# A change to a kernel

A Trainium2 kernel in raw Bass. Each change is traced through the code before it is run; then its result is given, and at the end why.

## The inputs

From the reference program:

~~~python
kernel_name = 'mk_adj_preln_d1_adj_512_03c6d8'
_drawn_inputs = setup_inputs
def setup_inputs(seed: int = 0):
    np.random.seed(seed)
    _w = jnp.asarray
    def _rec_inputs():
        import jax
        import jax.numpy as jnp
        _gk = jax.random.key(seed)
        x = 7.34e-05 + 1 * jax.random.normal(jax.random.fold_in(_gk, 1), (16, 1024, 512), jnp.float32)
        _w = (1.0 + jnp.arange(1024, dtype=jnp.float32)) ** -0.5
        _w = _w / _w.mean()
        _pij = jnp.clip(0.015625 * _w[:, None] * _w[None, :], 0.0, 1.0)
        _a = jax.random.uniform(jax.random.fold_in(_gk, 2), (1024, 1024)) < _pij
        _a = jnp.logical_or(_a, jnp.swapaxes(_a, -1, -2))
        _a = jnp.logical_or(_a, jnp.eye(1024, dtype=bool))
        _af = _a.astype(jnp.float32)
        adj = _af
        return x, adj
    x, adj = _rec_inputs()
    def _L0_gnn_setup():
        import jax, jax.numpy as jnp
        import numpy as np
        B, N, D, H = (16, 1025, 512, 8)
        LN_EPS = 1e-05
        def _make_mask(key, n):
            n_proto = n - 1
            adj = jax.random.bernoulli(key, 0.03, (n_proto, n_proto)).astype(jnp.float32)
            adj = jnp.clip(adj + adj.T + jnp.eye(n_proto, dtype=jnp.float32), 0.0, 1.0)
            mask = jnp.zeros((n, n), dtype=jnp.float32)
            mask = mask.at[0, :].set(1.0).at[:, 0].set(1.0)
            mask = mask.at[1:, 1:].set(adj)
            return mask
        key = jax.random.key(seed)
        ks = jax.random.split(key, 7)
        s = 1.0 / np.sqrt(D)
        return {'x': jax.random.normal(ks[0], (B, N, D), dtype=jnp.float32), 'w_qkv': jax.random.uniform(ks[1], (D, 3 * D), dtype=jnp.float32, minval=-s, maxval=s), 'w_proj': jax.random.uniform(ks[2], (D, D), dtype=jnp.float32, minval=-s, maxval=s), 'b_proj': jnp.zeros((D,), dtype=jnp.float32), 'ln_gamma': jnp.ones((D,), dtype=jnp.float32), 'ln_beta': jnp.zeros((D,), dtype=jnp.float32), 'attn_mask': _make_mask(ks[3], N)}
    _L0_gnn_all = _L0_gnn_setup()
    _L0_gnn_in = {k: v for k, v in _L0_gnn_all.items() if k in ('w_qkv', 'w_proj', 'b_proj', 'ln_gamma', 'ln_beta', )}
    del _L0_gnn_all
    return {
        "x": x,
        "adj": adj,
        "L0_gnn_w_qkv": _L0_gnn_in["w_qkv"],
        "L0_gnn_w_proj": _L0_gnn_in["w_proj"],
        "L0_gnn_b_proj": _L0_gnn_in["b_proj"],
        "L0_gnn_ln_gamma": _L0_gnn_in["ln_gamma"],
        "L0_gnn_ln_beta": _L0_gnn_in["ln_beta"],
    }
def setup_inputs(seed=0):
    import zlib
    import numpy as np
    out = dict(_drawn_inputs(seed))
    spreads = {'L0_gnn_b_proj': (0.0, 0.1), 'L0_gnn_ln_gamma': (1.0, 0.2), 'L0_gnn_ln_beta': (0.0, 0.1)}
    factors = {}
    for name, (base, spread) in spreads.items():
        noise = np.random.default_rng([zlib.crc32(name.encode()), seed]).standard_normal(out[name].shape)
        drawn = base * np.exp(spread * noise) if base else spread * noise
        out[name] = jnp.asarray(drawn.astype(out[name].dtype))
    for name, factor in factors.items():
        out[name] = (out[name] * factor).astype(out[name].dtype)
    return out
~~~

## The kernel

This version passes the check below. Parts that the changes do not touch are left out, as marked.

~~~python
from contextlib import ExitStack
import numpy as np
import concourse.bass as bass
from concourse import mybir
P = 128
B, N, D = 16, 1024, 512
HEADS = 8
HD = D // HEADS
TILES = N // P
KT = D // P
PAIRS = HEADS // 2
CHUNKS = TILES // 2
SLOTS = PAIRS * TILES
HALF = N // 2
RING = 4
F32 = mybir.dt.float32
F16 = mybir.dt.float16
BF16 = mybir.dt.bfloat16
I32 = mybir.dt.int32
ALU = mybir.AluOpType
ACT = mybir.ActivationFunctionType
AX_X = mybir.AxisListType.X
RMAX = bass.bass_isa.ReduceOp.max
EPS = 1e-5
ATT_LOG2_SCALE = 3
assert 4**ATT_LOG2_SCALE == HD
MASKED = -(2.0 ** 126)
HUGE = 3e38
# ... lines 29 to 31 left out
OUT_OF_PSUM = 2.0 ** (ATT_LOG2 - H_SCALE_LOG2)
P_SCALE = 2.0 ** 14
MANT = 23
SLOT = (
# ... lines 36 to 43 left out
)
assert len(SLOT) == SLOTS
FIRST = (
    (("qk", 0, 3), 0), (("v", 0, 1), 0), (("v", 0, 2), 0), (("v", 0, 3), 0), (("qk", 1, 0), 0),
    (("qk", 1, 1), 0), (("qk", 1, 2), 0), (("qk", 1, 3), 0), None, None, None,
)
HT_AT = {20 + t: t for t in range(TILES)}
STATS_AT = {12 + t: t for t in range(TILES)}
LOAD_AT = {22: (0, 0), 23: (1, 0), 24: (2, 0), 25: (3, 0), 2: (4, -1), 4: (5, -1), 5: (6, -1), 7: (7, -1)}
STORE_AT = {1: 0, 2: 1, 3: 2, 5: 3, 7: 4, 9: 5, 11: 6, 13: 7}
def unit_at(s, first, last):
    if first and s < len(FIRST):
        return FIRST[s]
    unit, of = SLOT[s]
    if last and (of > 0 or of == 0 and unit[0] == "proj"):
        return None
    return unit, of
def unit_before(s, first, last):
    if s:
        return unit_at(s - 1, first, last)
    if first:
        return None
    unit, of = SLOT[SLOTS - 1]
    return unit, of - 1
def build(nc, x, adj, w_qkv, w_proj, b_proj, gamma, beta, out):
    x_tiles = x.rearrange("b (t p) d -> (b t) p d", p=P)
    out_tiles = out.rearrange("b (t p) d -> (b t) p d", p=P)
    with ExitStack() as ctx:
        def sb(name, shape, dt):
            return ctx.enter_context(nc.sbuf_tensor(name, shape, dt))
        def psum(name, shape, dt):
            return ctx.enter_context(nc.psum_tensor(name, shape, dt))
        def sem(name):
            return ctx.enter_context(nc.semaphore(name))
# ... lines 78 to 82 left out
        bias_b = sb("bias_b", [P, D], F32)
        gamma_b = sb("gamma_b", [P, D], F32)
        beta_b = sb("beta_b", [P, D], F32)
        ident = sb("ident", [P, P], F32)
# ... lines 87 to 90 left out
        k_hi = sb("k_hi", [P, 2, N], F16)
        k_lo = sb("k_lo", [P, 2, N], F16)
        v = sb("v", [P, 2, 2, TILES, 2 * P], F16)
        probs_even = sb("probs_even", [P, 2, N], F32)
        pt = sb("pt", [P, 2, 2, 2, TILES, 2 * P], F16)
        ot_hi = sb("ot_hi", [P, PAIRS, N], F16)
        ot_lo = sb("ot_lo", [P, PAIRS, N], F16)
        xt = sb("xt", [P, RING, D], F32)
        o_t = sb("o_t", [P, 2, D], F32)
        norm_t = sb("norm_t", [P, D], F32)
        neg_max = sb("neg_max", [P, 2], F32)
        row_sum = sb("row_sum", [P, RING, 2], F32)
        inv_sum = sb("inv_sum", [P, 2, 2, 2], F32)
        inv_b = sb("inv_b", [P, 2, 2 * P], F32)
        o_f = sb("o_f", [P, 2, 2 * P], F32)
        x_st = sb("x_st", [P, 2, 6], F32)
        x_mv = sb("x_mv", [P, 2, 2], F32)
        x_aff = sb("x_aff", [P, 2, 4], F32)
        o_st = sb("o_st", [P, 2, 6], F32)
        o_mv = sb("o_mv", [P, 2, 2], F32)
        o_aff = sb("o_aff", [P, 2, 2], F32)
        minus_half = sb("minus_half", [P, 1], F32)
        minus_one = sb("minus_one", [P, 1], F32)
        eps = sb("eps", [P, 1], F32)
        w_stage = sb("w_stage", [P, KT, 3 * D], F32)
        x_next = w_stage[:].rearrange("p k n -> p (k n)")[:, 0:TILES * D].rearrange("p (t n) -> p t n", t=TILES)
        probs = (probs_even[:], w_stage[:].rearrange("p k n -> p (k n)")[:, TILES * D:].rearrange("p (h n) -> p h n", h=2))
        wo_stage = v[:, 1].rearrange("p e t n -> p (e t n)").bitcast(F32).rearrange("p (k n) -> p k n", k=KT)
# ... lines 119 to 132 left out
        inv_rows = nc.dram_tensor("inv_rows", (2, 2, 2 * P), F32).ap()
# ... lines 134 to 153 left out
        w_top_ready = sem("w_top_ready")
        w_max_ready = sem("w_max_ready")
        scale_ready = sem("scale_ready")
        w_high = sem("w_high")
        w_ready = sem("w_ready")
        mask_ready = sem("mask_ready")
        scores_ready = sem("scores_ready")
        masked = sem("masked")
        exp_ready = sem("exp_ready")
        inverted = sem("inverted")
        inv_out = sem("inv_out")
        inv_back = sem("inv_back")
        transposed = sem("transposed")
        pt_high = sem("pt_high")
        pt_ready = sem("pt_ready")
        heads_ready = sem("heads_ready")
        o_scaled = sem("o_scaled")
        ot_high = sem("ot_high")
        ot_ready = sem("ot_ready")
        done = {k: sem(f"{k}_done") for k in ("ht", "qk", "v", "proj")}
        high = {k: sem(f"{k}_high") for k in ("ht", "qk", "v")}
# ... lines 175 to 188 left out
        x_plus_o = sem("x_plus_o")
        o_gamma = sem("o_gamma")
        out_ready = sem("out_ready")
        carried = sem("carried")
        block = ctx.enter_context(nc.Block())
        def count(unit, b):
            if unit[0] in ("proj", "ht"):
                return b * TILES + unit[1] + 1
            if unit[0] == "qk":
                return (b * PAIRS + unit[1]) * 4 + unit[2] + 1
            return (b * 2 + unit[1]) * 4 + unit[2] + 1
        def since(eng, signal, n):
            if isinstance(n, int) and n <= 0:
                return
            eng.wait_ge(signal, n)
        def carry_wait():
            nc.vector.sem_inc(carried, 1)
        def ln_tile(t, first):
            return xt[:, t % RING, :] if first else x_next[:, t, :]
        def res_load(b, t):
            return 2 * (b + 1) + t // RING + 1
        def stores(b, t):
            return 2 * b + t // RING + 1
        def run(batch):
            for b in range(B):
                batch(b, b == 0, b == B - 1)
        @block.sync
        def _(sp):
            def load_x_next(b, half):
                tiles = slice(half * TILES // 2, (half + 1) * TILES // 2)
                x_rows = x[b].rearrange("(t p) d -> p t d", p=P)
                sp.dma_start(x_next[:, tiles, :], x_rows[:, tiles, :]).then_inc(x_next_loaded[half], 16)
            def load_res(b, t):
                r = t % RING
                if t >= RING:
                    sp.wait_ge(out_stored[r], 16 * stores(b, t - RING))
                elif isinstance(b, int) and b == 0:
                    sp.wait_ge(done["ht"], t + RING + 1)
                else:
                    sp.wait_ge(out_stored[r], 16 * stores(b - 1, t + RING))
                sp.dma_start(xt[:, r, :], x_tiles[b * TILES + t]).then_inc(x_loaded[r], 16)
            def store(b, t):
                r = t % RING
                sp.wait_ge(out_ready, b * TILES + t + 1)
                sp.dma_start(out_tiles[b * TILES + t], xt[:, r, :]).then_inc(out_stored[r], 16)
            def turn_sums(n):
                sp.wait_ge(inverted, n + 1)
                since(sp, inv_back, 32 * (n - 1))
                with nc.allow_non_contiguous_dma("one element for each row"):
                    sp.dma_start(inv_rows[n % 2].rearrange("h (s p) -> p (h s)", p=P),
                                 inv_sum[:, n % 2].rearrange("p h s -> p (h s)")).then_inc(inv_out, 16)
            def spread_sums(n):
                sp.wait_ge(inv_out, 16 * (n + 1))
                since(sp, o_scaled, n - 1)
                for h in range(2):
                    sp.dma_start(inv_b[h * HD:(h + 1) * HD, n % 2, :],
                                 inv_rows[n % 2, h:h + 1, :].broadcast_to([HD, 2 * P])).then_inc(inv_back, 16)
            def batch(b, first, last):
                if first:
                    sp.wait_ge(w_ready, KT)
                for s in range(SLOTS):
                    if s in STORE_AT and not first:
                        store(b - 1, STORE_AT[s])
                    if s in LOAD_AT:
                        t, of = LOAD_AT[s]
                        if not (first and of < 0 or last and of == 0):
                            load_res(b + of, t)
                    if s == 2:
                        if not first:
                            sp.wait_ge(done["ht"], count(("ht", TILES - 1), b))
                        for half in range(2):
                            load_x_next(b if last else b + 1, half)
                    n = (b * SLOTS + s) // 2 - 1
                    if n >= 0:
                        if s % 2 == 0:
                            turn_sums(n)
                        else:
                            spread_sums(n)
            for t in range(RING):
                sp.dma_start(xt[:, t, :], x_tiles[t]).then_inc(x_loaded[t], 16)
            w_rows = w_qkv.rearrange("(k p) n -> k p n", p=P)
            for k in range(KT):
                sp.dma_start(w_stage[:, k, :], w_rows[k]).then_inc(w_loaded[k], 16)
            for t in range(RING, TILES):
                sp.wait_ge(done["ht"], t - RING + 1)
                sp.dma_start(xt[:, t % RING, :], x_tiles[t]).then_inc(x_loaded[t % RING], 16)
            adj_rows = adj.rearrange("(t p) n -> p t n", p=P)
            for half in range(2):
                tiles = slice(half * TILES // 2, (half + 1) * TILES // 2)
                sp.dma_start(adj_stage[:, tiles, :], adj_rows[:, tiles, :]).then_inc(adj_loaded[half], 16)
            sp.dma_start(wo_stage, w_proj.rearrange("(k p) n -> p k n", p=P)).then_inc(w_out_loaded, 16)
            for row, tile, signal in ((b_proj, bias_b, bias_loaded), (gamma, gamma_b, gamma_loaded),
                                      (beta, beta_b, beta_loaded)):
                sp.dma_start(tile[:], row.rearrange("(a n) -> a n", a=1).broadcast_to([P, D])).then_inc(signal, 16)
            run(batch)
            turn_sums(B * SLOTS // 2 - 1)
            spread_sums(B * SLOTS // 2 - 1)
            for t in range(TILES):
                sp.wait_ge(out_ready, (B - 1) * TILES + t + 1)
                sp.dma_start(out_tiles[(B - 1) * TILES + t], x_next[:, t, :]).then_inc(out_stored[t % RING], 16)
            for r in range(RING):
                sp.wait_ge(out_stored[r], 16 * stores(B - 1, RING + r))
        @block.tensor
        def _(pe):
            def scores(b, s):
                w, j = s // TILES, s % TILES
                a, rows = w % 2, slice(j * P, (j + 1) * P)
                if j == 0:
                    pe.wait_ge(read["qk"], (b * PAIRS + w) * 4 + 3)
                if j == TILES // 2:
                    pe.wait_ge(read["qk"], (b * PAIRS + w) * 4 + 4)
                since(pe, exp_ready, 2 * (b * SLOTS + s))
                for n in range(2):
                    keys = slice(n * HALF, (n + 1) * HALF)
                    for i, (q, k) in enumerate(((q_lo, k_hi), (q_hi, k_lo), (q_hi, k_hi))):
                        for h in range(2):
                            part = slice(h * HD, (h + 1) * HD)
                            last = nc.tensor.matmul(ps_s[:, h, keys], q[part, a, rows], k[part, a, keys],
                                                    start=(i == 0), stop=(i == 2))
                last.then_inc(scores_ready, 1)
            def transposes(g, h):
                m = 2 * g + h
                pe.wait_ge(exp_ready, m + 1)
                for half in range(2):
                    since(pe, pt_ready, 2 * m - 1 + half)
                    for i in range(4):
                        t = half * 4 + i
                        last = nc.tensor.transpose(ps_t[:, half, i, :], probs[g % 2][:, h, t * P:(t + 1) * P], ident[:])
                    last.then_inc(transposed, 1)
            def values(b, w, c, part):
                n = (b * PAIRS + w) * CHUNKS + c
                if part == 0:
                    pe.wait_ge(pt_ready, 8 * (n + 1))
                    since(pe, o_scaled, n)
                if c == 0 and w % 2 == 0:
                    pe.wait_ge(read["v"], (b * 2 + w // 2) * 4 + 2 * part + 2)
# ... lines 325 to 333 left out
            def values_of(b, s, first):
                part = (s + 1) % 2
                n = s // 2 - 2 if part else (s - 3) // 2
                if n >= 0:
                    values(b, n // CHUNKS, n % CHUNKS, part)
                elif not first:
                    values(b - 1, PAIRS - 1, CHUNKS + n, part)
            def split_matmuls(dst, stationary, moving, tiles):
                for k in tiles:
                    for sa, mo in ((0, 1), (1, 0), (0, 0)):
                        last = nc.tensor.matmul(dst, stationary(k, sa), moving(k, mo), start=(k == 0 and mo == 1),
                                                stop=(k == KT - 1 and sa == mo))
                return last
# ... lines 347 to 376 left out
            def h_transposes(b, t, tile, bank):
                pe.wait_ge(h_ready, b * TILES + t + 1)
                for k in range(KT):
                    last = nc.tensor.transpose(bank[:, k * P:(k + 1) * P], tile[:, k * P:(k + 1) * P], ident[:])
                last.then_inc(done["ht"], 1)
            def batch(b, first, last):
                before = (("v", 0, 0), 0) if first else (SLOT[SLOTS - 1][0], b - 1)
                for s in range(SLOTS):
                    g = b * SLOTS + s
                    behind = s > 0 or not first
                    here = unit_at(s, first, last)
                    if first and s == SLOTS - 2:
                        pe.wait_ge(w_ready, KT + 1)
                    scores(b, s)
                    if behind:
                        transposes(g - 1, 0)
                    if here:
                        do(here[0], 0, 1, b + here[1], before, ps_f[:])
                    if behind:
                        transposes(g - 1, 1)
                    values_of(b, s, first)
                    if here:
                        before = (here[0], b + here[1])
                    if s in HT_AT and not last:
                        t = HT_AT[s]
                        pe.wait_ge(read[before[0][0]], count(*before))
                        h_transposes(b + 1, t, x_next[:, t, :], ps_f[:])
                        before = (("ht", t), b + 1)
            pe.wait_ge(ident_ready, 1)
            for t in range(TILES):
                if t >= len(spare):
                    pe.wait_ge(read["ht"], t - len(spare) + 1)
                h_transposes(0, t, xt[:, t % RING, :], spare[t % len(spare)])
            for k in range(KT):
                pe.wait_ge(w_ready, k + 1)
# ... lines 412 to 416 left out
            for h in range(2):
                transposes(B * SLOTS - 1, h)
            values(B - 1, PAIRS - 1, CHUNKS - 2, 1)
            for part in range(2):
                values(B - 1, PAIRS - 1, CHUNKS - 1, part)
            for t in range(TILES):
                n = t - len(spare)
                before = (("proj", n), B - 1) if n >= 0 else None
                do(("proj", t), 0, 1, B - 1, before, spare[t % len(spare)])
        @block.vector
        def _(dve):
            def invert_sums(n):
                dve.wait_ge(exp_ready, 4 * n + 4)
                since(dve, inv_out, 16 * (n - 1))
                nc.vector.reciprocal(inv_sum[:, n % 2].rearrange("p h s -> p s h"),
                                     row_sum[:, 2 * n % RING:2 * n % RING + 2, :]).then_inc(inverted, 1)
            def low_transposed(g, h, j, chunk):
                c, col = j // 2 % 2, j % 2 * P
                for half in range(2):
                    tiles = slice(half * 4, half * 4 + 4)
                    dve.wait_ge(pt_high, 2 * (2 * g + h) + half + 1)
                    nc.vector.scalar_tensor_tensor(
                        out=pt[:, c, 1, h, tiles, col:col + P], in0=ps_t[:, half, :, :], scalar=P_SCALE,
                        in1=pt[:, c, 0, h, tiles, col:col + P], op0=ALU.mult, op1=ALU.subtract).then_inc(pt_ready, 1)
            def mask_and_max(g, h, j, first_window):
                if first_window and h == 0:
                    dve.wait_ge(mask_ready, j + 1)
                dve.wait_ge(scores_ready, g + 1)
                carry_wait()
                nc.vector.tensor_tensor_reduce(ps_s[:, h, :], ps_s[:, h, :], mask[:, j, :], score_scale[:],
                                               HUGE, ALU.add, ALU.min, neg_max[:, h:h + 1]).then_inc(masked, 1)
            def scale_heads(n):
                dve.wait_ge(heads_ready, n + 1)
                dve.wait_ge(inv_back, 32 * (n + 1))
                since(dve, ot_ready, n - 1)
                nc.vector.scalar_tensor_tensor(out=o_f[:, n % 2, :], in0=ps_o[:], scalar=1.0 / P_SCALE,
                                               in1=inv_b[:, n % 2, :], op0=ALU.mult,
                                               op1=ALU.mult).then_inc(o_scaled, 1)
            def low_ht(b, t, bank):
                dve.wait_ge(high["ht"], b * TILES + t + 1)
                rows = slice(t * P, (t + 1) * P)
                nc.vector.scalar_tensor_tensor(
                    out=ht_lo[:, :, rows], in0=bank.rearrange("p (k n) -> p k n", k=KT),
                    scalar=2.0 ** H_SCALE_LOG2, in1=ht_hi[:, :, rows], op0=ALU.mult,
                    op1=ALU.subtract).then_inc(read["ht"], 1)
            def take(unit, b, bank):
                kind, n = unit[0], count(unit, b)
                dve.wait_ge(done[kind], n)
                if kind == "proj":
                    t = unit[1]
                    dve.wait_ge(x_plus_o, n)
                    nc.vector.scalar_tensor_tensor(
                        out=o_t[:, t % 2, :], in0=bank, scalar=proj_scale[:].bitcast(F32), in1=bias_b[:],
                        op0=ALU.mult, op1=ALU.add).then_inc(read[kind], 1)
                elif kind == "qk":
                    _, pair, i = unit
                    to, of = (q_lo, q_hi) if i % 2 else (k_lo, k_hi)
                    rows = slice(i // 2 * HALF, (i // 2 + 1) * HALF)
                    dve.wait_ge(high[kind], n)
                    nc.vector.scalar_tensor_tensor(
                        out=to[:, pair % 2, rows], in0=bank, scalar=OUT_OF_PSUM,
                        in1=of[:, pair % 2, rows], op0=ALU.mult, op1=ALU.subtract).then_inc(read[kind], 1)
                else:
                    _, half, i = unit
                    dve.wait_ge(high[kind], n)
                    tiles = slice(2 * i, 2 * i + 2)
                    nc.vector.scalar_tensor_tensor(
                        out=v[:, half, 1, tiles, :], in0=bank.rearrange("p (e n) -> p e n", e=2), scalar=OUT_OF_PSUM,
                        in1=v[:, half, 0, tiles, :], op0=ALU.mult, op1=ALU.subtract).then_inc(read[kind], 1)
            def o_statistics(t, n):
                dve.wait_ge(read["proj"], n)
                nc.vector.bn_stats(o_st[:, t % 2, :], o_t[:, t % 2, :]).then_inc(o_stats, 1)
                dve.wait_ge(o_stats, n)
                carry_wait()
                nc.vector.bn_aggr(o_mv[:, t % 2, :], o_st[:, t % 2, :]).then_inc(o_moments, 1)
            def standardise(b, t):
                n = b * TILES + t + 1
                dve.wait_ge(o_dev, n)
                since(dve, out_ready, n - 1)
                nc.vector.tensor_scalar(norm_t[:], o_t[:, t % 2, :], o_mv[:, t % 2, 0:1], o_aff[:, t % 2, 1:2],
                                        ALU.subtract, ALU.mult).then_inc(o_normed, 1)
            def x_statistics(b, t):
                n = b * TILES + t + 1
                first = isinstance(b, int) and b == 0
                if first:
                    dve.wait_ge(x_loaded[t % RING], 16 * (t // RING + 1))
                else:
                    dve.wait_ge(x_next_loaded[t // (TILES // 2)], 16 * b)
                since(dve, x_affine, n - 2)
                nc.vector.bn_stats(x_st[:, t % 2, :], ln_tile(t, first)).then_inc(x_stats, 1)
                dve.wait_ge(x_stats, n)
                carry_wait()
                nc.vector.bn_aggr(x_mv[:, t % 2, :], x_st[:, t % 2, :]).then_inc(x_moments, 1)
            def batch(b, first, last):
                for s in range(SLOTS):
                    g = b * SLOTS + s
                    here, prior = unit_at(s, first, last), unit_before(s, first, last)
                    behind = s > 0 or not first
                    j, chunk = (s - 1) % TILES, b * (SLOTS // 2) + (s - 1) // 2
                    if s % 2 and g >= 5:
                        scale_heads((g - 5) // 2)
                    mask_and_max(g, 0, s % TILES, first and s < TILES)
                    mask_and_max(g, 1, s % TILES, first and s < TILES)
                    if behind:
                        low_transposed(g - 1, 0, j, chunk)
                    if here:
                        take(here[0], b + here[1], ps_f[:])
                    if here and here[0][0] == "proj":
                        o_statistics(here[0][1], count(here[0], b + here[1]))
                    if prior and prior[0][0] == "proj":
                        standardise(b + prior[1], prior[0][1])
                    if s in STATS_AT and not last:
                        x_statistics(b + 1, STATS_AT[s])
                    if s % 2 == 0 and g >= 2:
                        invert_sums(g // 2 - 1)
                    if behind:
                        low_transposed(g - 1, 1, j, chunk)
                    if s in HT_AT and not last:
                        low_ht(b + 1, HT_AT[s], ps_f[:])
                    if first and s == 1:
                        largest_w_proj()
                        nc.vector.sem_inc(w_top_ready, 1)
                    if first and s == 4:
                        scale(1)
                    if first and s == 7:
                        low_w_proj()
            steps = [0]
            def prep(instruction):
                instruction.then_inc(w_prep, 1)
                steps[0] += 1
                dve.wait_ge(w_prep, steps[0])
            def largest_w_proj():
                dve.wait_ge(w_out_loaded, 16)
                prep(nc.vector.tensor_scalar(w_abs, wo_stage.rearrange("p k n -> p (k n)").bitcast(I32), 0x7FFFFFFF,
                                             None, ALU.bitwise_and))
                prep(nc.vector.tensor_reduce(w_top[:, 1:2], w_abs.bitcast(F32), AX_X, ALU.max))
            def scale(matrix):
                a = slice(matrix, matrix + 1)
                dve.wait_ge(w_max_ready, matrix + 1)
                prep(nc.vector.tensor_scalar(top_bits[:, a], w_all[:, a].bitcast(I32), 0x7F800000, None,
                                             ALU.bitwise_and))
                prep(nc.vector.tensor_scalar(clamped_bits[:, a], top_bits[:, a], float(80 << MANT), None, ALU.max))
                nc.vector.tensor_scalar(w_scale[:, a], clamped_bits[:, a], -1.0, float((254 + W_TOP_LOG2) << MANT),
                                        ALU.mult, ALU.add).then_inc(scale_ready, 1)
                dve.wait_ge(scale_ready, matrix + 1)
            def low_w_qkv(k):
                dve.wait_ge(w_high, k + 1)
                nc.vector.scalar_tensor_tensor(out=w_lo[:, k, :], in0=w_stage[:, k, :],
                                               scalar=w_scale[:, 0:1].bitcast(F32), in1=w_hi[:, k, :],
                                               op0=ALU.mult, op1=ALU.subtract).then_inc(w_ready, 1)
            def low_w_proj():
                dve.wait_ge(w_high, KT + 1)
                nc.vector.scalar_tensor_tensor(
                    out=wo_lo[:].rearrange("p k n -> p (k n)"), in0=wo_stage.rearrange("p k n -> p (k n)"),
                    scalar=w_scale[:, 1:2].bitcast(F32), in1=wo_hi[:].rearrange("p k n -> p (k n)"),
                    op0=ALU.mult, op1=ALU.subtract).then_inc(w_ready, 1)
                prep(nc.vector.tensor_scalar(product_bits[:, 1:2], clamped_bits[:, 0:1],
                                             -float((127 + 2 * W_TOP_LOG2 + ATT_LOG2) << MANT), None, ALU.add))
                prep(nc.vector.tensor_tensor(proj_scale[:], product_bits[:, 1:2], clamped_bits[:, 1:2], ALU.add))
            x_statistics(0, 0)
            x_statistics(0, 1)
# ... lines 578 to 590 left out
                low_w_qkv(k)
            prep(nc.vector.tensor_scalar(
                product_bits[:, 0:1], clamped_bits[:, 0:1], 2.0,
                -float((127 + 2 * (W_TOP_LOG2 + ATT_LOG2) + ATT_LOG2_SCALE) << MANT), ALU.mult, ALU.add))
            prep(nc.vector.tensor_scalar(score_scale[:], product_bits[:, 0:1].bitcast(F32), -1.0, None, ALU.mult))
            for i in range(3):
                take(("qk", 0, i), 0, spare_qk[i])
            take(("v", 0, 0), 0, ps_f[:])
            dve.wait_ge(bias_loaded, 16)
            run(batch)
            g = B * SLOTS - 1
            invert_sums(g // 2)
            for h in range(2):
                low_transposed(g, h, TILES - 1, g // 2)
            for n in (g // 2 - 1, g // 2):
                scale_heads(n)
            for t in range(TILES + 1):
                n = (B - 1) * TILES + t + 1
                if t < TILES:
                    if t >= 2:
                        dve.wait_ge(o_normed, n - 2)
                    take(("proj", t), B - 1, spare[t % len(spare)])
                    o_statistics(t, n)
                if t:
                    dve.wait_ge(o_dev, n - 1)
                    dve.wait_ge(x_plus_o, n - 1 + 2)
                    dve.wait_ge(o_normed, n - 1)
                    nc.vector.scalar_tensor_tensor(
                        out=x_next[:, t - 1, :], in0=norm_t[:], scalar=o_aff[:, (t - 1) % 2, 1:2],
                        in1=x_next[:, t - 1, :], op0=ALU.mult, op1=ALU.add).then_inc(out_ready, 1)
                if t < TILES:
                    dve.wait_ge(o_moments, n)
                    dve.wait_ge(out_ready, n - 1)
                    nc.vector.scalar_tensor_tensor(
                        out=norm_t[:], in0=o_t[:, t % 2, :], scalar=o_mv[:, t % 2, 0:1], in1=gamma_b[:],
                        op0=ALU.subtract, op1=ALU.mult).then_inc(o_normed, 1)
        @block.scalar
        def _(act):
            def high_ht(b, t, bank):
                act.wait_ge(done["ht"], b * TILES + t + 1)
                rows = slice(t * P, (t + 1) * P)
                nc.scalar.activation(ht_hi[:, :, rows], bank.rearrange("p (k n) -> p k n", k=KT),
                                     ACT.Copy, scale=2.0 ** H_SCALE_LOG2).then_inc(high["ht"], 1)
            def high_v(unit, b, bank):
                _, half, i = unit
                act.wait_ge(done["v"], count(unit, b))
                nc.scalar.activation(v[:, half, 0, 2 * i:2 * i + 2, :], bank.rearrange("p (e n) -> p e n", e=2),
                                     ACT.Copy, scale=OUT_OF_PSUM).then_inc(high["v"], 1)
            def high_qk(unit, b, bank):
                _, pair, i = unit
                to = q_hi if i % 2 else k_hi
                rows = slice(i // 2 * HALF, (i // 2 + 1) * HALF)
                act.wait_ge(done["qk"], count(unit, b))
                nc.scalar.activation(to[:, pair % 2, rows], bank, ACT.Copy, scale=OUT_OF_PSUM).then_inc(high["qk"], 1)
            def copy_transposed(g, h, j, chunk):
                if j % 2 == 0 and h == 0:
                    since(act, heads_ready, chunk - 1)
                    if isinstance(chunk, int) and chunk < 2:
                        act.wait_ge(mask_ready, TILES // 2 * (chunk + 1))
                c, col = j // 2 % 2, j % 2 * P
                for half in range(2):
                    act.wait_ge(transposed, 2 * (2 * g + h) + half + 1)
                    nc.scalar.activation(pt[:, c, 0, h, half * 4:half * 4 + 4, col:col + P], ps_t[:, half, :, :],
                                         ACT.Copy, scale=P_SCALE).then_inc(pt_high, 1)
            def high_heads(n):
                w, c = n // CHUNKS % PAIRS, n % CHUNKS
                act.wait_ge(o_scaled, n + 1)
                nc.scalar.activation(ot_hi[:, w, c * 2 * P:(c + 1) * 2 * P], o_f[:, n % 2, :],
                                     ACT.Copy).then_inc(ot_high, 1)
            def exponential(g, h):
                m = 2 * g + h
                act.wait_ge(masked, m + 1)
                since(act, transposed, 2 * (m - 4) + 2)
                nc.scalar.activation(probs[g % 2][:, h, :], ps_s[:, h, :], ACT.Exp,
                                     bias=neg_max[:, h:h + 1], scale=-1.0,
                                     accum_out=row_sum[:, g % RING, h:h + 1]).then_inc(exp_ready, 1)
            def relu_norm(b, t):
                act.wait_ge(x_affine, b * TILES + t + 1)
                tile = ln_tile(t, isinstance(b, int) and b == 0)
                nc.scalar.activation(tile, tile, ACT.Relu,
                                     bias=x_aff[:, t % 2, 3:4], scale=x_aff[:, t % 2, 1:2]).then_inc(h_ready, 1)
            def batch(b, first, last):
                for s in range(SLOTS):
                    g = b * SLOTS + s
                    behind = s > 0 or not first
                    j, chunk = (s - 1) % TILES, b * (SLOTS // 2) + (s - 1) // 2
                    if s % 2 and g >= 5:
                        high_heads((g - 5) // 2)
                    if behind:
                        copy_transposed(g - 1, 0, j, chunk)
                    exponential(g, 0)
                    here = unit_at(s, first, last)
                    if here and here[0][0] == "qk":
                        high_qk(here[0], b + here[1], ps_f[:])
                    if here and here[0][0] == "v":
                        high_v(here[0], b + here[1], ps_f[:])
                    exponential(g, 1)
                    if behind:
                        copy_transposed(g - 1, 1, j, chunk)
                    if s in HT_AT and not last:
                        high_ht(b + 1, HT_AT[s], ps_f[:])
                    if s - 1 in STATS_AT and not last:
                        relu_norm(b + 1, STATS_AT[s - 1])
                    if first and s == 6:
                        act.wait_ge(scale_ready, 2)
                        nc.scalar.activation(wo_hi[:], wo_stage, ACT.Copy,
                                             scale=w_scale[:, 1:2].bitcast(F32)).then_inc(w_high, 1)
# ... lines 698 to 720 left out
        def _(pool):
            def x_scale_and_shift(b, t):
                n, a = b * TILES + t + 1, t % 2
                pool.wait_ge(x_moments, n)
                since(pool, h_ready, n - 2)
                nc.gpsimd.tensor_tensor(x_aff[:, a, 0:1], x_mv[:, a, 1:2], eps[:], ALU.add).then_inc(x_var, 1)
                nc.gpsimd.tensor_tensor(x_aff[:, a, 2:3], x_mv[:, a, 0:1], minus_one[:], ALU.mult).then_inc(x_neg, 1)
                pool.wait_ge(x_var, n)
                nc.gpsimd.tensor_tensor(x_aff[:, a, 1:2], x_aff[:, a, 0:1], minus_half[:], ALU.pow).then_inc(x_dev, 1)
                pool.wait_ge(x_neg, n)
                pool.wait_ge(x_dev, n)
                nc.gpsimd.tensor_tensor(x_aff[:, a, 3:4], x_aff[:, a, 2:3], x_aff[:, a, 1:2],
                                        ALU.mult).then_inc(x_affine, 1)
            def add_beta(b, t):
                n, r = b * TILES + t + 1, t % RING
                pool.wait_ge(x_loaded[r], 16 * res_load(b, t))
                nc.gpsimd.tensor_tensor(xt[:, r, :], xt[:, r, :], beta_b[:], ALU.add).then_inc(x_plus_beta, 1)
            def reciprocal_deviation(b, t):
                n, a = b * TILES + t + 1, t % 2
                pool.wait_ge(o_moments, n)
                nc.gpsimd.tensor_tensor(o_aff[:, a, 0:1], o_mv[:, a, 1:2], eps[:], ALU.add).then_inc(o_var, 1)
                pool.wait_ge(o_var, n)
                nc.gpsimd.tensor_tensor(o_aff[:, a, 1:2], o_aff[:, a, 0:1], minus_half[:], ALU.pow).then_inc(o_dev, 1)
            def add_o(n, tile, a):
                pool.wait_ge(x_plus_beta, n)
                nc.gpsimd.tensor_tensor(tile, tile, o_t[:, a, :], ALU.add).then_inc(x_plus_o, 1)
            def low_heads(n):
                w, c = n // CHUNKS % PAIRS, n % CHUNKS
                rows = slice(c * 2 * P, (c + 1) * 2 * P)
                pool.wait_ge(ot_high, n + 1)
                nc.gpsimd.tensor_tensor(ot_lo[:, w, rows], o_f[:, n % 2, :], ot_hi[:, w, rows],
                                        ALU.subtract).then_inc(ot_ready, 1)
            def begin(b, t):
                add_beta(b, t)
                reciprocal_deviation(b, t)
                add_o(b * TILES + t + 1, xt[:, t % RING, :], t % 2)
            def finish(b, t):
                n, r = b * TILES + t + 1, t % RING
                pool.wait_ge(o_normed, n)
                nc.gpsimd.tensor_tensor(norm_t[:], norm_t[:], gamma_b[:], ALU.mult).then_inc(o_gamma, 1)
                pool.wait_ge(o_gamma, n)
                pool.wait_ge(x_plus_o, n + 2)
                nc.gpsimd.tensor_tensor(xt[:, r, :], xt[:, r, :], norm_t[:], ALU.add).then_inc(out_ready, 1)
            def batch(b, first, last):
                for s in range(SLOTS):
                    g = b * SLOTS + s
                    if s % 2 and g >= 5:
                        low_heads((g - 5) // 2)
                    prior = unit_before(s, first, last)
                    two_ago = unit_before(s - 1, first, last) if s else None if first else (SLOT[SLOTS - 2][0], -1)
                    if prior and prior[0][0] == "proj":
                        begin(b + prior[1], prior[0][1])
                    if two_ago and two_ago[0][0] == "proj":
                        finish(b + two_ago[1], two_ago[0][1])
                    if s in STATS_AT and not last:
                        x_scale_and_shift(b + 1, STATS_AT[s])
                if last:
                    for t in range(TILES):
                        pool.wait_ge(x_next_loaded[t // (TILES // 2)], 16 * B)
                        nc.gpsimd.tensor_tensor(x_next[:, t, :], x_next[:, t, :], beta_b[:],
                                                ALU.add).then_inc(x_plus_beta, 1)
            nc.gpsimd.memset(ident[:], 0.0).then_inc(zeroed, 1)
            for tile, value in ((minus_half, -0.5), (minus_one, -1.0), (eps, EPS)):
                nc.gpsimd.memset(tile[:], value).then_inc(consts_ready, 1)
            for a in range(2):
                nc.gpsimd.memset(o_t[:, a, :], 0.0).then_inc(x_plus_o, 1)
            pool.wait_ge(zeroed, 1)
            nc.gpsimd.affine_select(out=ident[:], in_=ident[:], compare_op=ALU.not_equal, fill=1.0, base=0,
                                    pattern=[[-1, P]], channel_multiplier=1).then_inc(ident_ready, 1)
            pool.wait_ge(consts_ready, 3)
            for t in range(KT + 2):
                x_scale_and_shift(0, t)
            pool.wait_ge(w_top_ready, 1)
            nc.gpsimd.partition_all_reduce(w_all[:, 0:1], w_top[:, 0:1], P, RMAX).then_inc(w_max_ready, 1)
            for t in range(KT + 2, TILES):
                x_scale_and_shift(0, t)
            for j in range(TILES):
                pool.wait_ge(adj_loaded[j // (TILES // 2)], 16)
                nc.gpsimd.tensor_scalar(mask[:, j, :], adj_stage[:, j, :], 0.0, MASKED, ALU.is_equal,
                                        ALU.mult).then_inc(mask_ready, 1)
            pool.wait_ge(w_top_ready, 2)
            nc.gpsimd.partition_all_reduce(w_all[:, 1:2], w_top[:, 1:2], P, RMAX).then_inc(w_max_ready, 1)
            pool.wait_ge(beta_loaded, 16)
            pool.wait_ge(gamma_loaded, 16)
            run(batch)
            for n in (B * SLOTS // 2 - 2, B * SLOTS // 2 - 1):
                low_heads(n)
            for t in range(TILES):
                reciprocal_deviation(B - 1, t)
                add_o((B - 1) * TILES + t + 1, x_next[:, t, :], t % 2)
INPUTS = ("x", "adj", "L0_gnn_w_qkv", "L0_gnn_w_proj", "L0_gnn_b_proj", "L0_gnn_ln_gamma", "L0_gnn_ln_beta")
def kernel(**inputs):
# ... lines 813 to 816 left out
    for name in INPUTS:
        a = np.ascontiguousarray(inputs[name])
        arrays[f"in_{name}"] = a
        args.append(nc.dram_tensor(f"in_{name}", a.shape, mybir.dt.from_np(a.dtype), kind="ExternalInput").ap())
    args.append(nc.dram_tensor("out", (B, N, D), F32, kind="ExternalOutput").ap())
# ... lines 822 to 825 left out
~~~

## The check

Each version is built for the chip and then run in the instruction-level simulator with its race detector on. The run must end, and the outputs must be finite and agree with the reference within bounds. A version can fail by a data race, a semaphore race, a deadlock, NaN or inf, wrong values, a read of memory that it has not written, or a refusal by the build. The simulator fills memory that was never written with NaN and refuses most reads of bytes that still belong to an earlier tile. The race detector takes semaphore waits and drains, with what follows from them, as order. Queue order serves between TensorE's matmuls and transposes, except in the row-tile case below; on another engine it does not order a compute instruction's write after an earlier compute instruction's read, whatever the distance. It also counts as data races, when nothing orders them, two engines on one PSUM bank and 32-partition quadrant, reads included; two matmuls from different row tiles of one tiling mode into one bank and quadrant; and two Pool instructions in which different Q7 cores both read or both write the same 16 partitions, the cores being counted from each operand's start partition. A wait on an engine's compute instruction covers its earlier compute instructions. Most reads of SBUF or PSUM bytes last written under another tensor's name are refused, padding included.

## Change 1, to the kernel above

~~~diff
--- before.py
+++ after.py
@@ -13,6 +13,7 @@
 SLOTS = PAIRS * TILES
 HALF = N // 2
 RING = 4
+BLOCK = 32
 F32 = mybir.dt.float32
 F16 = mybir.dt.float16
 BF16 = mybir.dt.bfloat16
@@ -97,10 +98,11 @@
         ot_lo = sb("ot_lo", [P, PAIRS, N], F16)
         xt = sb("xt", [P, RING, D], F32)
         o_t = sb("o_t", [P, 2, D], F32)
-        norm_t = sb("norm_t", [P, D], F32)
+        norm_t = sb("norm_t", [P, 2, D], F32)
         neg_max = sb("neg_max", [P, 2], F32)
         row_sum = sb("row_sum", [P, RING, 2], F32)
-        inv_sum = sb("inv_sum", [P, 2, 2, 2], F32)
+        inv_sum = sb("inv_sum", [P, 2, BLOCK], F32)
+        inv_turned = sb("inv_turned", [P, 2, BLOCK], F32)
         inv_b = sb("inv_b", [P, 2, 2 * P], F32)
         o_f = sb("o_f", [P, 2, 2 * P], F32)
         x_st = sb("x_st", [P, 2, 6], F32)
@@ -160,9 +162,11 @@
         scores_ready = sem("scores_ready")
         masked = sem("masked")
         exp_ready = sem("exp_ready")
+        sums_cleared = sem("sums_cleared")
         inverted = sem("inverted")
+        inv_in_rows = sem("inv_in_rows")
         inv_out = sem("inv_out")
-        inv_back = sem("inv_back")
+        inv_back = [sem(f"inv_back{c}") for c in range(2)]
         transposed = sem("transposed")
         pt_high = sem("pt_high")
         pt_ready = sem("pt_ready")
@@ -231,18 +235,19 @@
                 r = t % RING
                 sp.wait_ge(out_ready, b * TILES + t + 1)
                 sp.dma_start(out_tiles[b * TILES + t], xt[:, r, :]).then_inc(out_stored[r], 16)
-            def turn_sums(n):
-                sp.wait_ge(inverted, n + 1)
-                since(sp, inv_back, 32 * (n - 1))
-                with nc.allow_non_contiguous_dma("one element for each row"):
-                    sp.dma_start(inv_rows[n % 2].rearrange("h (s p) -> p (h s)", p=P),
-                                 inv_sum[:, n % 2].rearrange("p h s -> p (h s)")).then_inc(inv_out, 16)
+            def send_sums(n):
+                sp.wait_ge(inv_in_rows, n + 1)
+                since(sp, inv_back[n % 2], 32 * (n // 2))
+                rows = inv_rows[n % 2].rearrange("h (s q) -> (h s) q", s=2)
+                for block in range(P // BLOCK):
+                    q = slice(block * BLOCK, (block + 1) * BLOCK)
+                    sp.dma_start(rows[:, q], inv_turned[block * BLOCK:block * BLOCK + 4, n % 2, :]).then_inc(inv_out, 16)
             def spread_sums(n):
-                sp.wait_ge(inv_out, 16 * (n + 1))
+                sp.wait_ge(inv_out, 16 * (P // BLOCK) * (n + 1))
                 since(sp, o_scaled, n - 1)
                 for h in range(2):
                     sp.dma_start(inv_b[h * HD:(h + 1) * HD, n % 2, :],
-                                 inv_rows[n % 2, h:h + 1, :].broadcast_to([HD, 2 * P])).then_inc(inv_back, 16)
+                                 inv_rows[n % 2, h:h + 1, :].broadcast_to([HD, 2 * P])).then_inc(inv_back[n % 2], 16)
             def batch(b, first, last):
                 if first:
                     sp.wait_ge(w_ready, KT)
@@ -261,7 +266,7 @@
                     n = (b * SLOTS + s) // 2 - 1
                     if n >= 0:
                         if s % 2 == 0:
-                            turn_sums(n)
+                            send_sums(n)
                         else:
                             spread_sums(n)
             for t in range(RING):
@@ -281,7 +286,7 @@
                                       (beta, beta_b, beta_loaded)):
                 sp.dma_start(tile[:], row.rearrange("(a n) -> a n", a=1).broadcast_to([P, D])).then_inc(signal, 16)
             run(batch)
-            turn_sums(B * SLOTS // 2 - 1)
+            send_sums(B * SLOTS // 2 - 1)
             spread_sums(B * SLOTS // 2 - 1)
             for t in range(TILES):
                 sp.wait_ge(out_ready, (B - 1) * TILES + t + 1)
@@ -427,9 +432,12 @@
         def _(dve):
             def invert_sums(n):
                 dve.wait_ge(exp_ready, 4 * n + 4)
-                since(dve, inv_out, 16 * (n - 1))
-                nc.vector.reciprocal(inv_sum[:, n % 2].rearrange("p h s -> p s h"),
+                nc.vector.reciprocal(inv_sum[:, n % 2, 0:4].rearrange("p (h s) -> p s h", h=2),
                                      row_sum[:, 2 * n % RING:2 * n % RING + 2, :]).then_inc(inverted, 1)
+            def turn_sums(n):
+                dve.wait_ge(inverted, n + 1)
+                since(dve, inv_out, 16 * (P // BLOCK) * (n - 1))
+                nc.vector.transpose(inv_turned[:, n % 2, :], inv_sum[:, n % 2, :]).then_inc(inv_in_rows, 1)
             def low_transposed(g, h, j, chunk):
                 c, col = j // 2 % 2, j % 2 * P
                 for half in range(2):
@@ -447,7 +455,7 @@
                                                HUGE, ALU.add, ALU.min, neg_max[:, h:h + 1]).then_inc(masked, 1)
             def scale_heads(n):
                 dve.wait_ge(heads_ready, n + 1)
-                dve.wait_ge(inv_back, 32 * (n + 1))
+                dve.wait_ge(inv_back[n % 2], 32 * (n // 2 + 1))
                 since(dve, ot_ready, n - 1)
                 nc.vector.scalar_tensor_tensor(out=o_f[:, n % 2, :], in0=ps_o[:], scalar=1.0 / P_SCALE,
                                                in1=inv_b[:, n % 2, :], op0=ALU.mult,
@@ -492,8 +500,8 @@
             def standardise(b, t):
                 n = b * TILES + t + 1
                 dve.wait_ge(o_dev, n)
-                since(dve, out_ready, n - 1)
-                nc.vector.tensor_scalar(norm_t[:], o_t[:, t % 2, :], o_mv[:, t % 2, 0:1], o_aff[:, t % 2, 1:2],
+                since(dve, out_ready, n - 2)
+                nc.vector.tensor_scalar(norm_t[:, t % 2, :], o_t[:, t % 2, :], o_mv[:, t % 2, 0:1], o_aff[:, t % 2, 1:2],
                                         ALU.subtract, ALU.mult).then_inc(o_normed, 1)
             def x_statistics(b, t):
                 n = b * TILES + t + 1
@@ -516,9 +524,9 @@
                     if s % 2 and g >= 5:
                         scale_heads((g - 5) // 2)
                     mask_and_max(g, 0, s % TILES, first and s < TILES)
-                    mask_and_max(g, 1, s % TILES, first and s < TILES)
                     if behind:
                         low_transposed(g - 1, 0, j, chunk)
+                    mask_and_max(g, 1, s % TILES, first and s < TILES)
                     if here:
                         take(here[0], b + here[1], ps_f[:])
                     if here and here[0][0] == "proj":
@@ -531,6 +539,8 @@
                         invert_sums(g // 2 - 1)
                     if behind:
                         low_transposed(g - 1, 1, j, chunk)
+                    if s % 2 == 0 and g >= 2:
+                        turn_sums(g // 2 - 1)
                     if s in HT_AT and not last:
                         low_ht(b + 1, HT_AT[s], ps_f[:])
                     if first and s == 1:
@@ -597,9 +607,11 @@
                 take(("qk", 0, i), 0, spare_qk[i])
             take(("v", 0, 0), 0, ps_f[:])
             dve.wait_ge(bias_loaded, 16)
+            dve.wait_ge(sums_cleared, 1)
             run(batch)
             g = B * SLOTS - 1
             invert_sums(g // 2)
+            turn_sums(g // 2)
             for h in range(2):
                 low_transposed(g, h, TILES - 1, g // 2)
             for n in (g // 2 - 1, g // 2):
@@ -616,13 +628,13 @@
                     dve.wait_ge(x_plus_o, n - 1 + 2)
                     dve.wait_ge(o_normed, n - 1)
                     nc.vector.scalar_tensor_tensor(
-                        out=x_next[:, t - 1, :], in0=norm_t[:], scalar=o_aff[:, (t - 1) % 2, 1:2],
+                        out=x_next[:, t - 1, :], in0=norm_t[:, (t - 1) % 2, :], scalar=o_aff[:, (t - 1) % 2, 1:2],
                         in1=x_next[:, t - 1, :], op0=ALU.mult, op1=ALU.add).then_inc(out_ready, 1)
                 if t < TILES:
                     dve.wait_ge(o_moments, n)
                     dve.wait_ge(out_ready, n - 1)
                     nc.vector.scalar_tensor_tensor(
-                        out=norm_t[:], in0=o_t[:, t % 2, :], scalar=o_mv[:, t % 2, 0:1], in1=gamma_b[:],
+                        out=norm_t[:, t % 2, :], in0=o_t[:, t % 2, :], scalar=o_mv[:, t % 2, 0:1], in1=gamma_b[:],
                         op0=ALU.subtract, op1=ALU.mult).then_inc(o_normed, 1)
         @block.scalar
         def _(act):
@@ -757,10 +769,10 @@
             def finish(b, t):
                 n, r = b * TILES + t + 1, t % RING
                 pool.wait_ge(o_normed, n)
-                nc.gpsimd.tensor_tensor(norm_t[:], norm_t[:], gamma_b[:], ALU.mult).then_inc(o_gamma, 1)
+                nc.gpsimd.tensor_tensor(norm_t[:, t % 2, :], norm_t[:, t % 2, :], gamma_b[:], ALU.mult).then_inc(o_gamma, 1)
                 pool.wait_ge(o_gamma, n)
                 pool.wait_ge(x_plus_o, n + 2)
-                nc.gpsimd.tensor_tensor(xt[:, r, :], xt[:, r, :], norm_t[:], ALU.add).then_inc(out_ready, 1)
+                nc.gpsimd.tensor_tensor(xt[:, r, :], xt[:, r, :], norm_t[:, t % 2, :], ALU.add).then_inc(out_ready, 1)
             def batch(b, first, last):
                 for s in range(SLOTS):
                     g = b * SLOTS + s
@@ -784,6 +796,7 @@
                 nc.gpsimd.memset(tile[:], value).then_inc(consts_ready, 1)
             for a in range(2):
                 nc.gpsimd.memset(o_t[:, a, :], 0.0).then_inc(x_plus_o, 1)
+            nc.gpsimd.memset(inv_sum[:], 0.0).then_inc(sums_cleared, 1)
             pool.wait_ge(zeroed, 1)
             nc.gpsimd.affine_select(out=ident[:], in_=ident[:], compare_op=ALU.not_equal, fill=1.0, base=0,
                                     pattern=[[-1, P]], channel_multiplier=1).then_inc(ident_ready, 1)
~~~

### Trace

1. The diff, hunk by hunk.
 - `BLOCK = 32`.
 - `norm_t` becomes `[P, 2, D]`; `inv_sum` becomes `[P, 2, 32]`; `inv_turned` is new, `[P, 2, 32]`.
 - Semaphores: `sums_cleared` and `inv_in_rows` are new, and `inv_back` becomes two, by parity.
 - SP: `send_sums` issues four DMAs of `[4, 32]` into `inv_rows`; `spread_sums` waits for 64 per n.
 - DVE: `invert_sums` loses its `inv_out` wait; `turn_sums` is a transpose; `scale_heads` waits by parity.
 - `standardise` waits `out_ready` n-2.
 - `low_transposed(g - 1, 0)` moves ahead of `mask_and_max(g, 1)`.
 - Placement, tail and `finish` follow, and Pool gains a memset of `inv_sum`.

2. Layout of the sums. `inv_sum[:, n % 2, 0:4].rearrange("p (h s) -> p s h", h=2)` puts (h, s) in column 2h+s, matching the input slice `[P, 2 slots, 2 heads]`. The Trainium skill's VectorE page says the DVE transpose handles independent 32x32 blocks. So partition 32·block+i of `inv_turned`, column q, holds `inv_sum` of partition 32·block+q, column i. Rows 0..3 of each block are the four sums. The destination `"h (s q) -> (h s) q"` is row 2h+s, columns 32·block..+31. For block 2, i=1: h=0, s=1, q 64..95, i.e. element 128+64.. of head 0. The old layout put p of slot s at s·128+p, so the values agree.

3. Are columns 4..31 ever read unwritten? `nc.gpsimd.memset(inv_sum[:], 0.0).then_inc(sums_cleared, 1)` writes both halves under the same name, and DVE has `dve.wait_ge(sums_cleared, 1)` before `run(batch)`. Both the first reciprocal and the first transpose follow it. The sends read only partitions 0..3 of each block of `inv_turned`, which the transpose writes whole.

4. Is the reciprocal safe over an earlier transpose's read of the same half? `invert_sums(n)` no longer waits on `inv_out`, and DVE queue order is not enough. Take n=2, at g=6: it overwrites half 0, read by `turn_sums(0)` at g=2. It waits `exp_ready` 12, the exponential of g=5, h=1. That one waited `masked` 12, incremented by DVE in slot 5, after `turn_sums(0)`. A wait on an engine's compute instruction covers its earlier compute instructions, so the order is proven. For n=255 in the tail, `exp_ready` 1024 comes from slot 511, and `turn_sums(253)` sat in slot 508.

5. The transpose itself. Its read of the reciprocal: `dve.wait_ge(inverted, n + 1)`. Its write over half n%2 of `inv_turned`: `since(dve, inv_out, 16 * (P // BLOCK) * (n - 1))`; n=2 waits 64, which is all four DMAs of send 0. Operands are SBUF fp32 `[128, 32]`, one input, so no port or quadrant hazard. The Trainium skill does not give a dtype limit for it.

6. Can the shared `inv_out` be met by a mixture? SP issues send 0, then `spread_sums(0)` waits 64, then send 1. No DMA of send n starts before 64·n is full. At DVE's wait for 64·(n-1), increments of send n-1 begin only past that value. The four DMAs in one send are always awaited as a whole.

7. `inv_back` by parity. Send 2 waits `inv_back[0]` 32, send 3 waits `inv_back[1]` 32, send 254 waits 32·127: exactly the earlier spreads of that parity. That protects `inv_rows` from overwriting while it is read, and spread n's increments start only after spread n-2 is full. `scale_heads(n)` waits 32·(n//2+1): 32, 32, 64, 64, the right counts. `inv_b` reuse keeps `since(sp, o_scaled, n - 1)`.

8. Could this chain hang? `turn_sums(n)` in slot 2n+2 needs send n-2, which SP issues at slot 2n-2 after `inv_in_rows` n-1 from DVE slot 2n-2. The old reciprocal waited for the same send in the same slot. `spread_sums(n)` needs `scale_heads(n-2)` from slot 2n+1; `scale_heads(n)` comes at 2n+5. No cycle. Tail: n=255 is inverted, turned, sent and spread once, and the loops end at 254.

9. `norm_t`. `standardise` n writes half t%2 after `out_ready` n-2; the half's last user was `finish` n-2, whose add raised that count and follows the gamma multiply on Pool. TILES is 8, so parity carries over batches: n=9 (t=0) follows n=7 (t=6). `finish` indexes `t % 2` throughout, after `o_normed` n. The tail writes `t % 2` and reads `(t - 1) % 2`, with its stricter `out_ready` n-1 kept.

10. Did other buffers lean on the stronger `out_ready` wait? `take` of projection n overwrites `o_t[:, t % 2]`, read by `standardise` n-2. `x_plus_o` n covers Pool's add but not that read. At worst the read sits in slot g-1, just before `low_transposed(g - 2, 1)`. In slot g PE's `transposes(g - 1, 0)` waits `pt_ready` 4(g-1)-1, from that very instruction or later; then `transposed`, the copy, `pt_high` and `low_transposed(g - 1, 0)` return it to DVE before `take`. The same chain covers `o_mv`. `o_aff` is rewritten after `o_moments` n, a DVE instruction later than that `standardise`.

11. The reorder. Does `low_transposed(g - 1, 0)` need the mask of (g, 1)? It needs `pt_high` from `copy_transposed(g - 1, 0)`, which Act issues before `exponential(g, 0)`, and PE's transposes, issued after `scores(b, s)`. Neither waits on `masked` of (g, 1). In slot 1 the copy waits `mask_ready` 4, which Pool raises before its wait for `w_top_ready` 2. `neg_max[:, 1]` stays guarded: `scores_ready` g+1 implies `exp_ready` 2g. Each head of `ps_s` fills two banks alone, so mask (g, 1) does not meet exponential (g, 0) in a bank.

12. `row_sum` slots: the exponential of g=2n+4 waits on a mask issued after reciprocal n, so it does not overrun. Space grows by about 2.5 KiB per partition; with lines 78 to 82, 87 to 90 and 119 to 132 left out the total cannot be formed. Three more semaphores are small beside the 256 on the core, of which some are reserved, though the total is likewise unseen.

13. Weighing: no fault was found. The riskiest new access is the reciprocal's overwrite of `inv_sum` without its old wait, closed by `dve.wait_ge(exp_ready, 4 * n + 4)` through `masked`. What remains is the unseen space total and the transpose's dtype rules. The version is expected to pass.

Verdict before the run: it passes the check (chance of passing: 89 in 100).

### Result

The version passed the check. It also gave the right result on a Trainium2 chip.

## Why change 1 passed

A near version failed with a semaphore race:

~~~text
SemaphoreRace: SP (I-91) increments semaphore 138:inv_back from 32 to 48 and is not ordered after DVE (I-43773)'s wait for it >= 32, which can be met by SP (I-83) (incremented it to 16), SP (I-84) (incremented it to 32) and also by SP (I-84) (incremented it to 32) and this update: on hardware the wait may pass after either.
~~~

From that version to this one:

~~~diff
--- before.py
+++ after.py
@@ -167,5 +167,5 @@
         inv_in_rows = sem("inv_in_rows")
         inv_out = sem("inv_out")
-        inv_back = sem("inv_back")
+        inv_back = [sem(f"inv_back{c}") for c in range(2)]
         transposed = sem("transposed")
         pt_high = sem("pt_high")
@@ -238,5 +238,5 @@
             def send_sums(n):
                 sp.wait_ge(inv_in_rows, n + 1)
-                since(sp, inv_back, 32 * (n - 1))
+                since(sp, inv_back[n % 2], 32 * (n // 2))
                 rows = inv_rows[n % 2].rearrange("h (s q) -> (h s) q", s=2)
                 for block in range(P // BLOCK):
@@ -248,5 +248,5 @@
                 for h in range(2):
                     sp.dma_start(inv_b[h * HD:(h + 1) * HD, n % 2, :],
-                                 inv_rows[n % 2, h:h + 1, :].broadcast_to([HD, 2 * P])).then_inc(inv_back, 16)
+                                 inv_rows[n % 2, h:h + 1, :].broadcast_to([HD, 2 * P])).then_inc(inv_back[n % 2], 16)
             def batch(b, first, last):
                 if first:
@@ -456,5 +456,5 @@
             def scale_heads(n):
                 dve.wait_ge(heads_ready, n + 1)
-                dve.wait_ge(inv_back, 32 * (n + 1))
+                dve.wait_ge(inv_back[n % 2], 32 * (n // 2 + 1))
                 since(dve, ot_ready, n - 1)
                 nc.vector.scalar_tensor_tensor(out=o_f[:, n % 2, :], in0=ps_o[:], scalar=1.0 / P_SCALE,
~~~

The easiest place to break was the `inv_back` count, with two spread DMAs per n in flight. In the near version all spreads shared one semaphore. DVE's wait for 32 in `scale_heads(0)` should mean both DMAs of spread 0. `send_sums(1)` skipped its `inv_back` wait, since its value is 0, and `spread_sums(1)` waited only for `inv_out`. So a DMA of spread 1 (I-91, likely the first) could supply one of the two 16s, with I-84 giving the other, while I-83 was outstanding; the message lists that alternative.

Now spread 1 increments `inv_back[1]`. The next increments of `inv_back[0]` come from spread 2: `since(sp, inv_back[n % 2], 32 * (n // 2))` makes send 2 wait for 32, and `since(sp, o_scaled, n - 1)` puts spread 2 after `scale_heads(0)`.

The rule is the message's, and the DMA page agrees: two DMAs in flight that share a semaphore can fill each other's count.

The kernel before the change has the same shared count, and its printed waits do not put spread 1 after that DVE wait: `inverted` 2 comes from DVE slot 4, `scale_heads(0)` is in slot 5. Why it passed was not tested.

The trace in hindsight. Step 7 decided it: it recounted `inv_back` by parity and noted that spread n's increments start only after spread n-2 is full. It kept `since(sp, o_scaled, n - 1)` for `inv_b` reuse, without saying that the same wait also orders the increments after DVE's earlier wait. Step 6 gave the matching argument for `inv_out`, through SP's wait for 64. The pass settles step 12's open space total and step 5's doubt about the transpose's dtype; the first had rested on left-out lines. The chip result agrees.

To carry over. When DMAs of successive rounds increment one semaphore and a wait takes less than their total, check that a later round starts only after the earlier round's full count or after its consumer's wait; otherwise give each round in flight its own semaphore, as the split by parity does here.
